# A change to a kernel

A Trainium2 kernel in raw Bass. Each change is traced through the code before it is run; then its result is given, and at the end why.

## The inputs

From the reference program:

~~~python
kernel_name = 'mk_flamingo_gated_d2_seqx_r4_70f2af'
~~~

The reference program's inputs, by name, type and shape:

~~~text
x: float32 [4, 512, 256]
ctx_1024: float32 [4, 64, 256]
mask_1x1xSxS2_ik0: int32 [1, 1, 512, 64]
g_xattn: float32 [2]
g_ffn: float32 [2]
L0_xattn_Wq: float32 [256, 256]
L0_xattn_Wk: float32 [256, 256]
L0_xattn_Wv: float32 [256, 256]
L0_xattn_Wo: float32 [256, 256]
L0_ffn_Wr: float32 [256, 8]
L0_ffn_br: float32 [8]
L0_ffn_W1: float32 [8, 256, 1024]
L0_ffn_b1: float32 [8, 1024]
L0_ffn_W2: float32 [8, 1024, 512]
L0_ffn_b2: float32 [8, 512]
L0_ffn_W3: float32 [8, 512, 256]
L0_ffn_b3: float32 [8, 256]
L1_xattn_Wq_w: float32 [256, 256]
L1_xattn_Wq_b: float32 [256]
L1_xattn_Wk_w: float32 [256, 256]
L1_xattn_Wk_b: float32 [256]
L1_xattn_Wv_w: float32 [256, 256]
L1_xattn_Wv_b: float32 [256]
L1_xattn_Wo_w: float32 [256, 256]
L1_xattn_Wo_b: float32 [256]
L1_ffn_gate_w: float32 [2, 256]
L1_ffn_w1: float32 [2, 256, 1024]
L1_ffn_b1: float32 [2, 1024]
L1_ffn_w2: float32 [2, 1024, 256]
L1_ffn_b2: float32 [2, 256]
L1_ffn_sw1: float32 [256, 1024]
L1_ffn_sb1: float32 [1024]
L1_ffn_sw2: float32 [1024, 256]
L1_ffn_sb2: float32 [256]
~~~

## The kernel

This version passes the check below. Parts that the changes do not touch are left out, as marked.

~~~python
import numpy as np
from contextlib import ExitStack
import concourse.bass as bass
from concourse import mybir
F32 = mybir.dt.float32
F32R = mybir.dt.float32r
BF16 = mybir.dt.bfloat16
I32 = mybir.dt.int32
ALU = mybir.AluOpType
ACT = mybir.ActivationFunctionType
AX = mybir.AxisListType
B, S, D = 4, 512, 256
KEYS = 64
HEADS = 16
HD = D // HEADS
P = 128
T = B * S
NT = T // P
TB = S // P
C = D // P
PAIRS = HEADS // 2
HPC = HEADS // C
E0, F1, F2 = 8, 1024, 512
E1, FH = 2, 1024
M1, M2, MH = F1 // P, F2 // P, FH // P
SLOT = 256
HALVES = SLOT // P
SLOTS0 = T // SLOT + E0 - 1
# ... lines 29 to 34 left out
BITS = 4
HIDDEN_BANKS = (2, 3, 6, 7)
# ... lines 37 to 51 left out
    for _ in range(3):
# ... lines 53 to 58 left out
def normalise_on_vector(nc, dve, mv, var, tmp, rstd, shift, step, q):
    count = 7 * q
# ... lines 61 to 89 left out
def sigmoid_attention(nc, k, io):
# ... lines 91 to 93 left out
    LAST = len(NORMS) - 1
# ... lines 95 to 97 left out
    with ctx:
        def sb(name, shape, dt=F32):
            return ctx.enter_context(nc.sbuf_tensor(f"a_{name}", shape, dt))
        def sem(name):
            k["spent"].append(nc.alloc_semaphore(name=f"a_{name}"))
            return k["spent"][-1]
        w_raw, ctx_raw = k["w_raw"], k["ctx_raw"]
# ... lines 105 to 109 left out
        vz = k["vz"]
        head = k["head"]
        ln_st, ln_mv, ln_var, ln_tmp, ln_rstd, ln_shift = head.tiles
        ln_half = sb("ln_half", [P, TB])
        last_tmp, last_step = sb("last_tmp", [P, TB]), sem("last_step")
        xq = sb("xq", [P, TB, D])
# ... lines 116 to 122 left out
        warm = sb("warm", [P, 1])
# ... lines 124 to 129 left out
        wh_ok, wl_ok, kp_done, kT_ok, odd_ok, kzh_ok, kzl_ok = (
            sem(n) for n in ("wh_ok", "wl_ok", "kp_done", "kT_ok", "odd_ok", "kzh_ok", "kzl_ok"))
        vp_done, vz_ok, vz0, kz0 = sem("vp_done"), sem("vz_ok"), sem("vz0"), sem("kz0")
# ... lines 133 to 138 left out
        y_done, y_used, lg_done, lg_ok = (sem(n) for n in ("y_done", "y_used", "lg_done", "lg_ok"))
# ... lines 140 to 150 left out
        ps = k["ps"]
        block = ctx.enter_context(nc.Block(no_gpsimd_drain=True))
        @block.sync
        def _(sp):
# ... lines 155 to 166 left out
            for scratch, done in (("xs0", z0_st), ("ys0", z_st), ("xs1", z_st), ("ys1", z_st)):
                rows = k[scratch].shape[0]
# ... lines 169 to 179 left out
        def _(pool):
# ... lines 181 to 249 left out
        def _(act):
# ... lines 251 to 342 left out
        def _(dve):
# ... lines 344 to 400 left out
            def place(b, bank):
# ... lines 402 to 453 left out
            for b in range(B):
                dve.wait_ge(vp_done, C * (b % C + 1))
                src = ps[:, 6 + b % C, b // C * D:(b // C + 1) * D].rearrange("p (j a d) -> p j a d", a=2, d=HD)
# ... lines 457 to 486 left out
        def _(pe):
# ... lines 488 to 497 left out
                        last = nc.tensor.transpose(ps[:, c, i * P:(i + 1) * P], xq[:, i, c * P:(c + 1) * P], k["ident"][:])
# ... lines 499 to 581 left out
                        last = nc.tensor.transpose(ps[:, 5, c * SLOT + t * P:c * SLOT + (t + 1) * P], ex[:, t, c * P:(c + 1) * P], k["ident"][:])
# ... lines 583 to 639 left out
class EarlySlot:
# ... lines 641 to 645 left out
        def sem(name):
            self.spent.append(nc.alloc_semaphore(name=name))
            return self.spent[-1]
        self.nc, self.ps = nc, k["ps"]
# ... lines 650 to 654 left out
        self.rows, self.h2 = k["xn"][:, HALVES:HALVES + C], k["xn"][:, TB:TB + M2]
        self.w1_ld, self.w2_ld, self.w3_ld, self.b_ld = (sem(n) for n in ("ew1_ld", "ew2_ld", "ew3_ld", "eb_ld"))
        self.done, self.gelu_ok, self.y_done, self.y_st = (sem(n) for n in ("eh_done", "eg_ok", "ey_done", "ey_st"))
# ... lines 658 to 695 left out
    def gelu(self, act, chunks):
        for m in chunks:
# ... lines 698 to 702 left out
            self.nc.scalar.activation(self.hidden(m), self.bank(m), ACT.Gelu, bias=self.be[:, m:m + 1]).then_inc(self.gelu_ok, 1)
class Head:
    AHEAD = 2
    NORMS = 2 * B
    def __init__(self, nc, k, sb, stack):
# ... lines 708 to 714 stand in the diff
        self.upto = sb("rows_upto", [P, self.AHEAD, E0])
# ... lines 716 to 719 left out
    def tiles(self):
        return self.st, self.mv, self.var, self.tmp, self.rstd, self.shift
    def gather(self, pool, b):
        for t in range(b * TB, (b + 1) * TB):
            pool.indirect_dma_start(out=self.k["xn"][:, t, :], out_offset=None, in_=self.k["ys0"],
                                    in_offset=bass.IndirectOffsetOnAxis(ap=self.k["back0"][:, t:t + 1], axis=0)).then_inc(self.yg_ok[b], 16)
# ... lines 726 to 757 left out
def softmax_attention(nc, k, io):
# ... lines 759 to 768 left out
    with ctx:
        def sb(name, shape, dt=F32):
            return ctx.enter_context(nc.sbuf_tensor(f"s_{name}", shape, dt))
        def sem(name):
            return ctx.enter_context(nc.semaphore(f"s_{name}"))
# ... lines 774 to 780 stand in the diff
        bo_hi, bo_lo, ones_r = sb("bo_hi", [P, D], F32R), sb("bo_lo", [P, D], F32R), sb("ones_r", [P, P], F32R)
        rw, rw_hi, rw_lo = sb("rw", [P, C, E1]), sb("rw_hi", [P, C, E1], F32R), sb("rw_lo", [P, C, E1], F32R)
        mask_i, cap = sb("mask_i", [P, TB, KEYS], I32), sb("cap", [P, TB, KEYS])
        sc = sb("sc", [P, 3, HEADS, KEYS])
# ... lines 785 to 798 left out
        y_done, y_used, lg_done, lg_ok = (sem(n) for n in ("y_done", "y_used", "lg_done", "lg_ok"))
        fb_ld, f1_ld, f2_ld = sem("fb_ld"), [sem(f"f1_ld{h}") for h in range(2)], [sem(f"f2_ld{h}") for h in range(2)]
        f1h_ok, f1l_ok, f2h_ok, f2l_ok = (sem(n) for n in ("f1h_ok", "f1l_ok", "f2h_ok", "f2l_ok"))
        u_hb, u_relu, u_hh, u_hl, u_y, u_used = (sem(n) for n in ("u_hb", "u_relu", "u_hh", "u_hl", "u_y", "u_used"))
# ... lines 803 to 808 stand in the diff
        @block.sync
        def _(sp):
            sp.wait_ge(bo0, 1)
            sp.dma_start(bo[0:1, :], io["bo"]).then_inc(c_ld, 16)
# ... lines 813 to 818 stand in the diff
                sp.dma_start(f32(sw1_lo(h)), k["fw"][0, E1, :, h * FH:(h + 1) * FH]).then_inc(f1_ld[h], 16)
# ... lines 820 to 823 left out
        def _(pool):
            nc.gpsimd.memset(bo[:], 0.0).then_inc(bo0, 1)
# ... lines 826 to 832 stand in the diff
            pool.wait_ge(yg_ok[2], 16 * TB)
            head.gather(pool, 3)
            for n in range(NT + 1):
                if n < NT:
                    pool.wait_ge(mx_ok, n + 1)
                    nc.gpsimd.tensor_tensor(sc[:, n % 3], sc[:, n % 3], top[:, n % 2, :, None].to_broadcast([P, HEADS, KEYS]),
                                            ALU.subtract).then_inc(sub_ok, 1)
                if 1 <= n < NT + 1:
                    pool.wait_ge(sum_ok, n)
                    nc.gpsimd.tensor_tensor(sc[:, (n - 1) % 3], sc[:, (n - 1) % 3],
                                            rden[:, (n - 1) % 2, :, None].to_broadcast([P, HEADS, KEYS]), ALU.mult).then_inc(nm_ok, 1)
# ... lines 844 to 852 left out
        def _(act):
# ... lines 854 to 925 left out
        def _(dve):
# ... lines 927 to 983 left out
            def weights_lo(w):
                nc.vector.tensor_tensor(w_lo[:, w], w_raw[:, 2 + w], f32(w_hi[:, w]), ALU.subtract).then_inc(wl_ok, 1)
# ... lines 986 to 991 stand in the diff
            nc.vector.tensor_copy(bo_hi[:], bo[:]).then_inc(cst_ok, 1)
# ... lines 993 to 996 left out
            nc.vector.tensor_copy(ones_r[:].rearrange("p (a n) -> p a n", a=2), cap[:, 0:1, :].to_broadcast([P, 2, KEYS])).then_inc(cst_ok, 1)
            dve.wait_ge(cst_ok, 6)
            nc.vector.tensor_scalar(cap[:], mask_i[:], 0.0, HUGE - MASKED, ALU.not_equal, ALU.mult).then_inc(cap_ok, 1)
            dve.wait_ge(cap_ok, 1)
# ... lines 1001 to 1006 stand in the diff
            head.add_rows(dve, 2)
# ... lines 1008 to 1042 left out
        def _(pe):
            def input_T(b):
                pe.wait_ge(n1_ok, b + 1)
                if b:
# ... lines 1047 to 1053 stand in the diff
                pe.wait_ge(wl_ok, WQ + 1)
                if b:
# ... lines 1056 to 1064 left out
            def scores(n):
# ... lines 1066 to 1070 left out
                t = slice(i * P, (i + 1) * P)
                for c in range(C):
                    last = mm3(nc, ps[:, 6 + c, :], qT_hi[:, b % 2, c, t], qT_lo[:, b % 2, c, t],
# ... lines 1074 to 1079 stand in the diff
                for j in range(PAIRS):
                    last = nc.tensor.transpose(ps[:, 4 + j // 4, (j % 4) * P:(j % 4 + 1) * P],
                                               sc[:, n % 3, 2 * j:2 * j + 2, :].rearrange("p h n -> p (h n)"), k["ident"][:])
# ... lines 1083 to 1131 left out
            def second_layer(u):
                pe.wait_ge(f2l_ok, 2)
                for t in range(HALVES):
# ... lines 1135 to 1138 left out
                    r = slice(t * P, (t + 1) * P)
                    for j in range(MH):
                        if t == 0:
                            pe.wait_ge(u_hl, u * MH + j + 1)
                        d = slice(j % 4 * D, (j % 4 + 1) * D)
# ... lines 1144 to 1149 stand in the diff
            scores(0)
            for n in range(TICKS):
# ... lines 1152 to 1195 left out
def routing_steps(nc, k, L, sb, sem):
    E = E1 if L else E0
    lg, pos, meta, xs = (k[f"{n}{L}"] for n in ("lg", "pos", "meta", "xs"))
# ... lines 1199 to 1203 left out
    if L:
        spare = k["lg0"][:].rearrange("p t e -> p (t e)").rearrange("p (n e t) -> p n e t", e=E, t=NT)
        tot, inside, upto = (spare[:, i] for i in range(3))
        place = spare[:, 3].rearrange("p e t -> p (e t)").rearrange("p (t e) -> p t e", e=E)
    else:
        tot, inside, upto = (sb(n, [P, E, NT])[:] for n in ("tot", "inside", "upto"))
        place = sb("place", [P, NT, E])[:]
# ... lines 1211 to 1217 left out
    word = sb("word", [P, E])
    posf = top
    chain_s, consts, oh_ok, pre_ok, pos_ok, scat, meta_ok = (
        sem(n) for n in ("r_chain", "consts", "oh_ok", "pre_ok", "pos_ok", "scat", "meta_ok"))
    if L:
        exp_step = sem("exp_step")
    ps = k["ps"]
# ... lines 1225 to 1292 left out
    def on_pe(pe):
        pe.wait_ge(oh_ok, 1)
        rows = oh_b[:].rearrange("p t e -> p (t e)")
# ... lines 1296 to 1298 left out
def slots_of(nc, eng, meta, e, most):
    word = eng.value_load(meta[0:1, bass.ds(e, 1)], min_val=0, max_val=(((E0 << BITS) + most) << BITS) + most)
# ... lines 1301 to 1305 left out
def experts_phase(nc, k, io):
    BL = M1 + M2
    UNIT_BITS = (E0 * T // P).bit_length() - 1
    ctx = ExitStack()
    with ctx:
        def sb(name, shape, dt=F32):
            return ctx.enter_context(nc.sbuf_tensor(f"e_{name}", shape, dt))
        def sem(name):
            k["early"].spent.append(nc.alloc_semaphore(name=f"e_{name}"))
            return k["early"].spent[-1]
        early = k["early"]
        w1_raw, w2_raw, w3_raw = early.w1, early.w2, early.w3
        head = k["head"]
# ... lines 1319 to 1327 left out
        RING = len(HIDDEN_BANKS)
# ... lines 1329 to 1331 left out
        warm = sb("warm", [P, 2])
        be, be_next = sb("be", [P, BL]), sb("be_next", [P, BL])
        be_ok = sem("be_ok")
        xg = sb("xg", [P, HALVES, D])
        gT_hi, gT_lo = sb("gT_hi", [P, C, SLOT], F32R), sb("gT_lo", [P, C, SLOT], F32R)
        h32 = sb("h32", [P, RING, SLOT])
        h_hi, h_lo = sb("h_hi", [P, BL, SLOT], F32R), sb("h_lo", [P, BL, SLOT], F32R)
        yo = k["xn"][:, 0:HALVES]
        b_ld, w1_ld, w3_ld, xg_ld = (sem(n) for n in ("b_ld", "w1_ld", "w3_ld", "xg_ld"))
        y_st = k["y0_st"]
        w1h_ok, w1l_ok, w2h_ok, w2l_ok, w3h_ok, w3l_ok = (sem(n) for n in ("w1h_ok", "w1l_ok", "w2h_ok", "w2l_ok", "w3h_ok", "w3l_ok"))
        gt_done, gh_ok, gl_ok, hb_done = (sem(n) for n in ("gt_done", "gh_ok", "gl_ok", "hb_done"))
        gelu_ok, hh_ok, hl_ok, y_done, y_used = (sem(n) for n in ("gelu_ok", "hh_ok", "hl_ok", "y_done", "y_used"))
        ps, meta, xs, ys = k["ps"], k["meta0"], k["xs0"], k["ys0"]
        LAST, UNITS, BLOCKS = B - 1, T // SLOT, T // P
# ... lines 1347 to 1350 left out
        slots, some, ends, seen, ones, word = (sb(n, [P, w]) for n, w in (
            ("r_slots", E0), ("r_some", E0), ("r_ends", E0 + 1), ("r_prior", E0 + 1), ("r_ones", E0), ("r_word", E0)))
        spare, count = sb("r_spare", [P, E0]), sb("r_count", [P, SLOTS0 + 1])
        past, rowf = sb("r_past", [P, SLOTS0 + 1, E0]), sb("r_rowf", [P, SLOTS0 + 1])
        rows = sb("r_rows", [1, SLOTS0 + 1], I32)
        skip, visit, visit_ok = sb("r_skip", [P, SLOTS0 + 1, E0]), sb("r_visit", [1, SLOTS0 + 1], I32), sem("visit_ok")
        rest, full, origin = sb("r_rest", [P, E0]), sb("r_full", [P, E0]), sb("r_start", [P, 2])
        counted, early_at, early_ok = sb("r_counted", [P, SLOTS0 + 1]), sb("r_early", [1, 1], I32), sem("early_ok")
        bounds, posy = sb("r_bounds", [P, E0]), sb("r_posy", [P, NT])
# ... lines 1360 to 1370 stand in the diff
        xu = sb("xu", [P, D])
        yu, hu, w1u = sb("yu", [P, D]), sb("hu", [P, BL, P]), sb("w1u", [P, M1, C, P])
        b3u, one = sb("b3u", [1, D]), sb("one", [1, P])
        u1_ld, u2_ld, u3_ld, ux_ld, ub3_ld = sem("u1_ld"), [sem(f"u2_ld{a}") for a in range(2)], sem("u3_ld"), sem("ux_ld"), sem("ub3_ld")
        ub1_ld, ub2_ld = sem("ub1_ld"), sem("ub2_ld")
# ... lines 1376 to 1392 stand in the diff
        UNIT_BANK = 1
        WORDS = (2 * SLOTS0 + 2 << UNIT_BITS) - 1
        def unit_word(eng, u):
            word = eng.value_load(words[0:1, bass.ds(u, 1)], min_val=0, max_val=WORDS)
            why = "the table is built with these bounds"
            block = nc.s_assert_within(eng.snap(word & ((1 << UNIT_BITS) - 1)), 0, E0 * BLOCKS - 1, skip_runtime_bounds_check_because=why)
            place = nc.s_assert_within(eng.snap(word >> UNIT_BITS), 0, 2 * SLOTS0 + 1, skip_runtime_bounds_check_because=why)
            return block, place
# ... lines 1401 to 1406 left out
        def _(sp):
            sp.wait_ge(meta_ok, 4)
            sp.wait_ge(early.done, M1)
            with sp.Fori(0, E0) as e:
                n0, n1, v = slots_of(nc, sp, meta, e, SLOTS0)
                with sp.If(n0 < n1):
# ... lines 1413 to 1418 left out
                    for h in range(2):
                        sp.wait_ge(w2l_ok, v * M2 + (h + 1) * M2 // 2)
                        cols = slice(h * M2 // 2, (h + 1) * M2 // 2)
                        sp.dma_start(w2_raw[:, cols], io["W2"][bass.ds(e * P, P), cols]).then_inc(w2_ld[h], 16)
                    sp.wait_ge(w3l_ok, v + 1)
                    sp.wait_ge(early.y_done, HALVES)
                    sp.dma_start(w3_raw[:], io["W3"][bass.ds(e * P, P)]).then_inc(w3_ld, 16)
# ... lines 1426 to 1429 left out
            sp.dma_start(be_next[:, M1:BL], io["b12"][:, M1:BL]).then_inc(b_ld, 16)
            for which in range(2):
                for f in range(E1 + 1):
                    if which and f == 0:
                        sp.wait_ge(w2l_ok, visits * M2 + M2)
                    if which and f == 1:
# ... lines 1436 to 1442 stand in the diff
            sp.dma_start(xu[:], xs[bass.ds(block * P, P), :]).then_inc(ux_ld, 16)
            units = unit_count(sp)
            with sp.Fori(0, units) as u:
                e = unit_expert(sp, u)
                ahead, _ = unit_word(sp, u + 1)
                sp.wait_ge(uhb_done, u * BL + M1)
# ... lines 1449 to 1454 stand in the diff
                    sp.dma_start(w2_raw[:, cols], io["W2"][bass.ds(e * P, P), cols]).then_inc(u2_ld[a], 16)
# ... lines 1456 to 1464 stand in the diff
            def bucket_of(s):
                block = pool.value_load(rows[0:1, bass.ds(s, 1)], min_val=0, max_val=E0 * UNITS)
                return xs[bass.ds(block * SLOT, SLOT), :].rearrange("(t p) d -> p t d", p=P)
            def result_in_front_of(s):
                place = pool.value_load(result_at[0:1, bass.ds(s, 1)], min_val=0, max_val=2 * SLOTS0 + 1)
                return ys[bass.ds(place * P, SLOT), :].rearrange("(t p) d -> p t d", p=P)
            def slot(s, e=None):
                pool.wait_ge(gt_done, s + 1)
                pool.dma_start(xg[:], bucket_of(s + 1)).then_inc(xg_ld, 16)
                pool.wait_ge(y_used, HALVES * s + HALVES)
                if e is not None:
                    pool.dma_start(b3e[:], io["b3"][:, bass.ds(e * D, D)]).then_inc(b3_ld, 16)
                pool.dma_start(result_in_front_of(s), yo).then_inc(y_st, 16)
            for j in range(BLOCKS):
                nc.gpsimd.memset(step[:, j:j + 1], float(j * P)).then_inc(consts, 1)
            nc.gpsimd.memset(ones[:], 1.0).then_inc(consts, 1)
            nc.gpsimd.memset(ends[:, 0:1], 0.0).then_inc(consts, 1)
            nc.gpsimd.memset(seen[:, 0:1], 0.0).then_inc(consts, 1)
            nc.gpsimd.memset(first[:, 0:1], 0.0).then_inc(consts, 1)
# ... lines 1484 to 1489 stand in the diff
            for j in range(SLOTS0 + 1):
                nc.gpsimd.memset(count[:, j:j + 1], float(j)).then_inc(consts, 1)
            pool.wait_ge(r_pos_ok, 1)
            for t in range(LAST * TB, NT):
                pool.indirect_dma_start(out=xs, out_offset=bass.IndirectOffsetOnAxis(ap=k["pos0"][:, t:t + 1], axis=0),
                                        in_=k["xn"][:, t, :], in_offset=None).then_inc(k["scat0"], 16)
            nc.clear_and_free_semaphores(k["spent"])
            nc.gpsimd.memset(warm[:], 0.0).then_inc(zero_ok, 1)
            e = pool.value_load(early.star[0:1, 0:1], min_val=0, max_val=E0 - 1)
            pool.dma_start(b3e[:], io["b3"][:, bass.ds(e * D, D)]).then_inc(b3_ld, 16)
            pool.wait_ge(rows_ok, 1)
# ... lines 1501 to 1503 left out
            nc.gpsimd.memset(yo, 0.0).then_inc(zero_ok, 1)
# ... lines 1505 to 1512 stand in the diff
                with pool.If(n0 < n1):
# ... lines 1514 to 1519 left out
            pool.wait_ge(y_used, HALVES * n1 + HALVES)
            pool.dma_start(result_in_front_of(n1), yo).then_inc(y_st, 16)
            pool.wait_ge(early_ok, 1)
            place = pool.value_load(early_at[0:1, 0:1], min_val=HALVES, max_val=2 * SLOTS0)
            pool.wait_ge(y_used, HALVES)
            pool.dma_start(ys[bass.ds(place * P, SLOT), :].rearrange("(t p) d -> p t d", p=P), early.y).then_inc(early.y_st, 16)
            pool.wait_ge(gate_ok, 1)
            pool.wait_ge(need_ok, 1)
            needs = [pool.value_load(meta[0:1, E0 + 3 + b:E0 + 4 + b], min_val=0, max_val=E0) for b in range(Head.AHEAD)]
# ... lines 1529 to 1535 stand in the diff
        @block.scalar
        def _(act):
            def slot(s, v=None):
                for m in range(BL):
                    act.wait_ge(hb_done, s * BL + m + 2)
                    act.wait_ge(hl_ok, s * BL + m + 1)
                    nc.scalar.activation(h32[:, m % RING], ps[:, HIDDEN_BANKS[m % RING], 0:SLOT], ACT.Gelu,
                                         bias=be[:, m:m + 1]).then_inc(gelu_ok, 1)
                    if v is not None and m in W2_AT:
# ... lines 1545 to 1547 left out
                        nc.scalar.activation(w2_hi[:, i], w2_raw[:, i], ACT.Copy).then_inc(w2h_ok, 1)
                    if v is not None and m == W3_AT:
                        act.wait_ge(w3_ld, 16 * v + 16)
                        act.wait_ge(y_done, (s + 1) * HALVES + 1)
                        nc.scalar.activation(w3_hi[:], w3_raw[:], ACT.Copy).then_inc(w3h_ok, 1)
                    if m == M1 - 1:
                        transposed(s + 1)
            def transposed(s):
                act.wait_ge(gt_done, s + 1)
# ... lines 1557 to 1563 stand in the diff
                    w = slice(h * Q1, (h + 1) * Q1)
                    nc.scalar.activation(w1_hi[:, w], w1_raw[:, w], ACT.Copy).then_inc(w1h_ok, 1)
            early.gelu(act, range(early.SPLIT, BL))
# ... lines 1567 to 1580 left out
                    first_weights(v + 1)
                act.end_ifs()
# ... lines 1583 to 1594 stand in the diff
                    if m == M1:
                        act.wait_ge(ub2_ld, 16 * u + 16)
                    act.wait_ge(uhb_done, u * BL + BL + m + 1)
                    nc.scalar.activation(hu[:, m], ps[:, HIDDEN_BANKS[m % RING], 0:P], ACT.Gelu,
# ... lines 1599 to 1609 stand in the diff
                dve.wait_ge(gh_ok, s + 1)
                nc.vector.tensor_tensor(gT_lo[:], ps[:, 0, :].rearrange("p (c n) -> p c n", c=C), f32(gT_hi[:]),
                                        ALU.subtract).then_inc(gl_ok, 1)
            def finish(s, loads):
                dve.wait_ge(b3_ld, 16 * loads)
                dve.wait_ge(y_st, 16 * s)
                for t in range(HALVES):
                    dve.wait_ge(y_done, HALVES * s + t + 2)
                    nc.vector.tensor_tensor(yo[:, t], ps[:, 4 + t, 0:D], b3e[:], ALU.add).then_inc(y_used, 1)
            def slot(s, v, first):
                for m in range(BL):
                    n = s * BL + m
                    dve.wait_ge(gelu_ok, n + 1 + RING)
                    nc.vector.tensor_copy(h_hi[:, m], h32[:, m % RING]).then_inc(hh_ok, 1)
                    dve.wait_ge(hh_ok, n + 1)
                    nc.vector.tensor_tensor(h_lo[:, m], h32[:, m % RING], f32(h_hi[:, m]), ALU.subtract).then_inc(hl_ok, 1)
# ... lines 1626 to 1677 left out
            nc.vector.tensor_copy(rows[:], rowf[0:1, :]).then_inc(rows_ok, 1)
# ... lines 1679 to 1681 left out
            nc.vector.tensor_scalar(result_at[:, 1:SLOTS0 + 2], rowf[0:1, :], float(HALVES), None, ALU.add).then_inc(rows_ok, 1)
# ... lines 1683 to 1687 left out
            link(nc.vector.tensor_scalar(word_u[:], count[:, 0:E0], float(BLOCKS), float(HALVES << UNIT_BITS), ALU.mult, ALU.add))
            link(nc.vector.scalar_tensor_tensor(out=word_u[:], in0=full[:], scalar=float(HALVES + (HALVES << UNIT_BITS)), in1=word_u[:],
                                                op0=ALU.mult, op1=ALU.add))
            link(nc.vector.scalar_tensor_tensor(out=word_u[:], in0=first[:, 0:E0], scalar=float(1 << UNIT_BITS), in1=word_u[:],
                                                op0=ALU.mult, op1=ALU.add))
# ... lines 1693 to 1702 stand in the diff
                                         bounds[:, None, :].to_broadcast([P, NT, E0]), ALU.is_ge))
            link(nc.vector.tensor_tensor(after[:], after[:], spare[:, None, :].to_broadcast([P, NT, E0]), ALU.mult))
# ... lines 1705 to 1707 left out
            nc.vector.tensor_copy(k["back0"][:], posy[:]).then_inc(rows_ok, 1)
# ... lines 1709 to 1731 left out
            with dve.Fori(0, E0) as e:
                n0, n1, v = slots_of(nc, dve, meta, e, SLOTS0)
                with dve.If(n0 < n1):
# ... lines 1735 to 1740 left out
                    dve.wait_ge(gelu_ok, n1 * BL + RING)
# ... lines 1742 to 1744 left out
            link(nc.vector.tensor_tensor(need[:], head.upto[:], early.gap[:, None, :].to_broadcast([P, Head.AHEAD, E0]), ALU.add))
            link(nc.vector.tensor_scalar(spare[:], slots[:], float(SLOT), None, ALU.mult))
            link(nc.vector.tensor_tensor(need[:], need[:], spare[:, None, :].to_broadcast([P, Head.AHEAD, E0]), ALU.is_gt))
            link(nc.vector.tensor_scalar(want[:], upto[:, 0:E0], 1.0, None, ALU.add))
# ... lines 1749 to 1755 stand in the diff
                                               ps[:, UNIT_BANK, m * B * KEYS:(m + 1) * B * KEYS].rearrange("p (b n) -> p b n", b=B),
                                               bk[:, m:m + 1], None, ALU.add)
            last.then_inc(kT_ok, 1)
            dve.wait_ge(kT_ok, 1)
# ... lines 1760 to 1772 stand in the diff
                    nc.vector.tensor_scalar(of_head(whole, h), by_head(f32(part)), k["head_rows"][:, h:h + 1], None, ALU.mult)
            head.add_rows(dve, 0)
            head.sums(dve, 0, 0)
            head.norm_chain(dve, 0)
            head.first_norm(dve)
            head.add_rows(dve, 1)
# ... lines 1779 to 1781 left out
        def _(pe):
# ... lines 1783 to 1789 left out
            def slot(s, v):
# ... lines 1791 to 1799 left out
                for m in range(M2):
# ... lines 1801 to 1808 left out
                    pe.wait_ge(w2l_ok, (v + 1) * M2 + m + 1)
# ... lines 1810 to 1816 left out
                pe.wait_ge(y_used, HALVES * s + 2)
                for j in range(M2):
                    pe.wait_ge(hl_ok, s * BL + M1 + j + 1 + RING)
                    for t in range(HALVES):
                        r = slice(t * P, (t + 1) * P)
                        last = mm3(nc, ps[:, 4 + t, 0:D], h_hi[:, M1 + j, r], h_lo[:, M1 + j, r], w3_hi[:, j], w3_lo[:, j], j == 0, j == M2 - 1)
                        if j == M2 - 1:
# ... lines 1824 to 1830 stand in the diff
            ranked, below, ones = ps[:, 1, 0:TB * E0].rearrange("p (t e) -> p t e", e=E0), k["below"][:], k["ones_b"][:]
# ... lines 1832 to 1835 left out
            for m in range(M2):
# ... lines 1837 to 1841 left out
            total = pe.value_load(meta[0:1, E0 + 1:E0 + 2], min_val=1, max_val=SLOTS0)
            with pe.Fori(0, total) as s:
                v = pe.value_load(visit[0:1, bass.ds(s, 1)], min_val=0, max_val=E0 - 1)
                slot(s, v)
            def transpose_unit(u):
                pe.wait_ge(ux_ld, 16 * u + 16)
                for c in range(C):
                    last = nc.tensor.transpose(ps[:, 0, c * P:(c + 1) * P], xu[:, c * P:(c + 1) * P], k["ident"][:])
# ... lines 1850 to 1868 stand in the diff
                pe.wait_ge(u1_ld, 16 * u + 16)
                for m in range(M1):
                    pe.wait_ge(ugelu_ok, u * BL + m + 1)
                    for c in range(C):
                        last = nc.tensor.matmul(ps[:, HIDDEN_BANKS[m % RING], 0:P], w1u[:, m, c], guT[:, c], start=c == 0, stop=c == C - 1)
                    last.then_inc(uhb_done, 1)
                transpose_unit(u + 1)
                for m in range(M2):
                    if m % (M2 // 2) == 0:
                        pe.wait_ge(u2_ld[m // (M2 // 2)], 16 * u + 16)
                    pe.wait_ge(ugelu_ok, u * BL + M1 + m + 1)
                    for j in range(M1):
                        if m == 0:
                            pe.wait_ge(ugelu_ok, u * BL + j + 1 + RING)
                        last = nc.tensor.matmul(ps[:, HIDDEN_BANKS[m % RING], 0:P], w2_raw[:, m, j], hu[:, j], start=j == 0, stop=j == M1 - 1)
                    last.then_inc(uhb_done, 1)
# ... lines 1885 to 1898 left out
                    last = nc.tensor.transpose(ps[:, c, i * P:(i + 1) * P], head.xq[:, i, c * P:(c + 1) * P], k["ident"][:])
            last.then_inc(head.t1_done, 1)
def last_ffn_phase(nc, k, io, out):
    FF = E1 + 1
    UNITS = T // SLOT
    PB = UNITS // B
    ctx = ExitStack()
    with ctx:
        def sb(name, shape, dt=F32):
            return ctx.enter_context(nc.sbuf_tensor(f"f_{name}", shape, dt))
        def sem(name):
            return ctx.enter_context(nc.semaphore(f"f_{name}"))
# ... lines 1911 to 1935 left out
        RING = len(HIDDEN_BANKS)
        h32 = k["vz"][:].rearrange("p b j d -> p b (j d)")
        h_hi, h_lo = sb("h_hi", [P, MH, SLOT], F32R), sb("h_lo", [P, MH, SLOT], F32R)
        chain_s = sem("chain")
        b_ld, wh_ok, wl_ok, xg_ld, y_st, got, x_ok, o_st = (
# ... lines 1941 to 1944 left out
        relu_ok, hh_ok, hl_ok, y_done, y_used = (sem(n) for n in ("relu_ok", "hh_ok", "hl_ok", "y_done", "y_used"))
        ps, meta, xs, ys = k["ps"], k["meta1"], k["xs1"], k["ys1"]
# ... lines 1947 to 1953 left out
        def _(sp):
# ... lines 1955 to 1965 left out
        def _(pool):
# ... lines 1967 to 1975 left out
            for e in range(E1):
                n0, n1, _ = slots_of(nc, pool, meta, e, SLOTS1)
# ... lines 1978 to 1992 left out
        def _(act):
# ... lines 1994 to 2013 left out
            for e in range(E1):
                n0, n1, _ = slots_of(nc, act, meta, e, SLOTS1)
# ... lines 2016 to 2023 left out
        def _(dve):
# ... lines 2025 to 2077 left out
            for e in range(E1):
                n0, n1, _ = slots_of(nc, dve, meta, e, SLOTS1)
# ... lines 2080 to 2102 left out
        def _(pe):
# ... lines 2104 to 2143 left out
            for e in range(E1):
                n0, n1, _ = slots_of(nc, pe, meta, e, SLOTS1)
# ... lines 2146 to 2152 left out
def build(nc, io, out):
    ctx = ExitStack()
    with ctx:
        def sb(name, shape, dt=F32):
            return ctx.enter_context(nc.sbuf_tensor(name, shape, dt))
        k = {
            "ps": ctx.enter_context(nc.psum_tensor("psum", [P, 8, 512], F32)),
            "x": sb("x_res", [P, NT, D]),
            "xn": sb("x_norm", [P, NT, D]),
            "ident": sb("ident", [P, P]),
# ... lines 2163 to 2165 left out
            "w_raw": sb("w_raw", [P, 4, C, D]), "ctx_raw": sb("ctx_raw", [P, C, B, KEYS]),
# ... lines 2167 to 2172 left out
        table = k["lg1"][:].rearrange("p t e -> p (t e)")
# ... lines 2174 to 2176 left out
        k["scat0"], k["y0_st"], k["yu_st"] = (ctx.enter_context(nc.semaphore(n)) for n in ("scat0", "y0_st", "yu_st"))
        k["wa_ld"], k["ctx_ld"] = (ctx.enter_context(nc.semaphore(n)) for n in ("wa_ld", "ctx_ld"))
        k["fw"] = nc.dram_tensor("fw", (2, E1 + 1, P, 2 * FH), F32, kind="Internal").ap()
        for n, rows in (("xs0", E0 * T + SLOT), ("ys0", (SLOTS0 + 2) * SLOT), ("xs1", (SLOTS1 + 1) * SLOT), ("ys1", (SLOTS1 + 1) * SLOT)):
            k[n] = nc.dram_tensor(n, (rows, D), F32, kind="Internal").ap()
        k["vz"] = sb("vz", [P, B, PAIRS, 2 * HD])
# ... lines 2183 to 2185 left out
        with ExitStack() as outer:
            def osb(name, shape, dt=F32):
                return outer.enter_context(nc.sbuf_tensor(name, shape, dt))
            k["zeros"] = osb("zeros", [P, 1024 // P * D])
            k["early"] = EarlySlot(nc, k, osb)
            with ExitStack() as inner:
                def isb(name, shape, dt=F32):
                    return inner.enter_context(nc.sbuf_tensor(name, shape, dt))
# ... lines 2194 to 2205 left out
def kernel(**inputs):
# ... lines 2207 to 2243 left out
    rows = "(b t p) d -> b p t d"
    io = dict(ap)
# ... lines 2246 to 2248 left out
        io[n] = ap[n].to_broadcast([P, ap[n].shape[1]])
    build(nc, io, out.rearrange(rows, b=B, p=P))
    r = run_bass_kernel_spmd(nc, [{f"in_{n}": v for n, v in arrays.items()}], core_ids=[0])
    return r.results[0]["out_0"].reshape(B, S, D)
~~~

## The check

Each version is built for the chip and then run in the instruction-level simulator with its race detector on. The run must end, and the outputs must be finite and agree with the reference within bounds. A version can fail by a data race, a semaphore race, a deadlock, NaN or inf, wrong values, a read of memory that it has not written, or a refusal by the build. The simulator fills memory that was never written with NaN and refuses most reads of bytes that still belong to an earlier tile.

## Change 1, to the kernel above

~~~diff
--- before.py
+++ after.py
@@ -708,7 +708,7 @@
         def sem(name):
             return stack.enter_context(nc.semaphore(f"h_{name}"))
         self.nc, self.k = nc, k
-        self.xq = k["w_raw"][:, 0:2].rearrange("p w c d -> p (w c) d")
+        self.xq = k["vz"][:].rearrange("p b j d -> p b (j d)")
         self.st, self.mv = sb("ln_st", [P, TB, 6]), sb("ln_mv", [P, self.NORMS, TB, 2])
         self.var, self.tmp = (sb(n, [P, TB]) for n in ("ln_var", "ln_tmp"))
         self.rstd, self.shift = (sb(n, [P, self.NORMS, TB]) for n in ("ln_rstd", "ln_shift"))
@@ -774,7 +774,7 @@
         kz_hi, kz_lo, vz, w_raw = k["kz_hi"], k["kz_lo"], k["vz"], k["w_raw"]
         w_hi, w_lo = sb("w_hi", [P, 2, C, D], F32R), sb("w_lo", [P, 2, C, D], F32R)
         head = k["head"]
-        ln_rstd, ln_shift, xq = head.rstd, head.shift, head.xq
+        ln_rstd, ln_shift, xq = head.rstd, head.shift, sb("xq", [P, TB, D])
         qT_hi, qT_lo = sb("qT_hi", [P, 2, C, S], F32R), sb("qT_lo", [P, 2, C, S], F32R)
         oT_hi, oT_lo = sb("oT_hi", [P, C, S], F32R), sb("oT_lo", [P, C, S], F32R)
         bq, bo = sb("bq", [P, C]), sb("bo", [P, D])
@@ -803,6 +803,10 @@
         WQ, WO = range(2)
         ps = k["ps"]
         gate, gate_ok = sb("gate", [P, 2]), sem("gate_ok")
+        bv, v_ld, twice_ok, vp_done, vz_ok = sb("bv", [P, D]), sem("v_ld"), sem("twice_ok"), sem("vp_done"), sem("vz_ok")
+        twice = sc[:, 2].rearrange("p h n -> p (h n)").rearrange("p (c b t n) -> p c b t n", c=C, b=B, t=2)
+        def value_rows(b):
+            return ps[:, 4 + b % 2, b // 2 * D:(b // 2 + 1) * D]
         CLD = 16 * 3
         sw1_hi, sw1_lo, sw2_hi, sw2_lo = k["sw1_hi"], k["sw1_lo"], k["sw2_hi"], k["sw2_lo"]
         block = ctx.enter_context(nc.Block(no_gpsimd_drain=True))
@@ -813,6 +817,7 @@
             sp.dma_start(mask_i[:], io["mask"]).then_inc(c_ld, 16)
             sp.dma_start(rw[:], io["rw"][1]).then_inc(c_ld, 16)
             sp.dma_start(bq[:], io["bq"]).then_inc(fb_ld, 16)
+            sp.dma_start(bv[:], io["bv"]).then_inc(v_ld, 16)
             sp.dma_start(k["fb1"][:], io["fb1"]).then_inc(fb_ld, 16)
             sp.wait_ge(xa_ok, 1)
             for h in range(2):
@@ -826,7 +831,7 @@
             nc.gpsimd.memset(gate[:], 0.0).then_inc(gate_ok, 1)
             pool.wait_ge(gate_ok, 1)
             units = pool.value_load(k["meta0"][0:1, E0 + 2:E0 + 3], min_val=1, max_val=E0)
-            pool.wait_ge(k["yu_st"], units * 16 + 16)
+            pool.wait_ge(k["yu_st"], units * 16 + 32)
             nc.gpsimd.tensor_tensor(gate[:, 1:2], gate[:, 0:1], gate[:, 0:1], ALU.add).then_inc(gate_ok, 1)
             pool.wait_ge(gate_ok, 2)
             head.gather(pool, 2)
@@ -986,6 +991,8 @@
             nc.vector.tensor_copy(w_hi[:, WQ], w_raw[:, 2 + WQ]).then_inc(wq_ok, 1)
             dve.wait_ge(wq_ok, 1)
             weights_lo(WQ)
+            nc.vector.tensor_copy(twice.rearrange("p c b t n -> p (c b) t n"), k["ctx_raw"][:].rearrange("p c b n -> p (c b) n")[:, :, None, :]
+                                  .to_broadcast([P, C * B, 2, KEYS])).then_inc(twice_ok, 1)
             transposed_lo(0, th1_ok, tl1_ok)
             dve.wait_ge(c_ld, CLD)
             nc.vector.tensor_copy(rw_hi[:], rw[:]).then_inc(cst_ok, 1)
@@ -1001,6 +1008,15 @@
             nc.vector.tensor_scalar(cap[:], cap[:], MASKED, None, ALU.add).then_inc(cap_ok, 1)
             dve.wait_ge(wh_ok, 1)
             weights_lo(WO)
+            dve.wait_ge(v_ld, 16)
+            dve.wait_ge(vp_done, B)
+            for b in range(B):
+                src = value_rows(b).rearrange("p (j a d) -> p j a d", a=2, d=HD)
+                for a in range(2):
+                    r = slice(a * KEYS, (a + 1) * KEYS)
+                    last = nc.vector.tensor_tensor(k["vz"][r, b, :, a * HD:(a + 1) * HD], src[r, :, a, :],
+                                                   bv[r, :].rearrange("p (j a d) -> p j a d", a=2, d=HD)[:, :, a, :], ALU.add)
+            last.then_inc(vz_ok, 1)
             dve.wait_ge(fb_ld, 32)
             q_lo(0)
             transposed_lo(1, th1_ok, tl1_ok)
@@ -1047,7 +1063,8 @@
                     pe.wait_ge(tl1_ok, b)
                 for c in range(C):
                     for i in range(TB):
-                        last = nc.tensor.transpose(ps[:, c, i * P:(i + 1) * P], xq[:, i, c * P:(c + 1) * P], k["ident"][:])
+                        rows = xq if b else head.xq
+                        last = nc.tensor.transpose(ps[:, c, i * P:(i + 1) * P], rows[:, i, c * P:(c + 1) * P], k["ident"][:])
                 last.then_inc(t1_done, 1)
             def q_proj(b):
                 pe.wait_ge(tl1_ok, b + 1)
@@ -1074,6 +1091,8 @@
                                kz_hi[:, b, c, :], kz_lo[:, b, c, :], True, True)
                 last.then_inc(s_done, 1)
             def probs_T(n):
+                if n == 0:
+                    pe.wait_ge(vz_ok, 1)
                 pe.wait_ge(nm_ok, n + 1)
                 if n:
                     pe.wait_ge(pc_ok, n)
@@ -1144,6 +1163,12 @@
                         last = mm3(nc, ps[:, 4 + t, 0:D], uh_hi[:, j, r], uh_lo[:, j, r],
                                    sw2_hi(j // 4)[:, d], sw2_lo(j // 4)[:, d], j == 0, j == MH - 1)
                     last.then_inc(u_y, 1)
+            pe.wait_ge(twice_ok, 1)
+            for b in range(B):
+                for c in range(C):
+                    last = nc.tensor.matmul(value_rows(b), twice[:, c, b].rearrange("p t n -> p (t n)"),
+                                            w_raw[:, 1, c, :], start=c == 0, stop=c == C - 1)
+                last.then_inc(vp_done, 1)
             q_proj(0)
             input_T(1)
             pe.wait_ge(cst_ok, 6)
@@ -1360,11 +1385,12 @@
         after, gone = sb("r_after", [P, NT, E0]), sb("r_gone", [P, NT])
         consts, r_link, r_oh_ok, r_ranked, r_pos_ok, meta_ok, rows_ok = (
             sem(n) for n in ("consts", "r_link", "r_oh_ok", "r_ranked", "r_pos_ok", "meta_ok", "rows_ok"))
-        CONSTS = BLOCKS + SLOTS0 + 1 + E0 + 8
+        CONSTS = BLOCKS + SLOTS0 + 1 + E0 + 9
         blocks, half, first, upto, word_u = (sb(n, [P, w]) for n, w in (
             ("r_blocks", E0), ("r_half", E0), ("r_first", E0 + 1), ("r_upto", E0 + 1), ("r_wordu", E0)))
         mine, theirs, wordf = sb("r_mine", [P, E0 + 2, E0]), sb("r_theirs", [P, E0 + 2, E0]), sb("r_wordf", [P, E0 + 2])
-        words, whose = (sb(n, [1, E0 + 2], I32) for n in ("r_words", "r_whose"))
+        shifted, whose = sb("r_words", [1, E0 + 3], I32), sb("r_whose", [1, E0 + 2], I32)
+        words = shifted[:, 1:]
         result_at = sb("r_result", [1, SLOTS0 + 2], I32)
         beu1, beu2 = sb("beu1", [P, M1]), sb("beu2", [P, M2])
         guT = sb("guT", [P, C, P])
@@ -1376,17 +1402,14 @@
         ut_done, ug_ok, uhb_done, ugelu_ok, uy_done, uy_used = (
             sem(n) for n in ("ut_done", "ug_ok", "uhb_done", "ugelu_ok", "uy_done", "uy_used"))
         kz_hi, kz_lo = k["kz_hi"], k["kz_lo"]
-        bk, bv = sb("bk", [P, C]), sb("bv", [P, D])
-        twice, twice_ok = hu[:, 0:M1].rearrange("p m n -> p (m n)").rearrange("p (c b t n) -> p c b t n", c=C, b=B, t=2), sem("twice_ok")
+        bk = sb("bk", [P, C])
         kT = xg[:].rearrange("p t d -> p (t d)")
         kT_hi, kT_lo = (t[:].rearrange("p c n -> p (c n)") for t in (gT_hi, gT_lo))
         need, want, needed = sb("r_need", [P, Head.AHEAD, E0]), sb("r_want", [P, E0]), sb("r_needed", [P, Head.AHEAD])
         gate, gate_ok, need_ok = sb("gate", [P, 2]), sem("gate_ok"), sem("need_ok")
-        kb_ld, kp_done, vp_done, kT_ok, kTh_ok, kTl_ok = (sem(n) for n in ("kb_ld", "kp_done", "vp_done", "kT_ok", "kTh_ok", "kTl_ok"))
+        kb_ld, kp_done, kT_ok, kTh_ok, kTl_ok = (sem(n) for n in ("kb_ld", "kp_done", "kT_ok", "kTh_ok", "kTl_ok"))
         def of_head(t, h):
             return t[:, :, :, h * KEYS:(h + 1) * KEYS].rearrange("p b c n -> p (b c) n")
-        def value_rows(b):
-            return ps[:, 4 + b % 2, b // 2 * D:(b // 2 + 1) * D]
         def by_head(t):
             return t.rearrange("p (m n) -> p m n", n=KEYS)
         yu_st = k["yu_st"]
@@ -1436,7 +1459,6 @@
                         sp.wait_ge(w3l_ok, visits + 1)
                     sp.dma_start(k["fw"][which, f], io["fw"][which, f]).then_inc(fw_st, 16)
             sp.dma_start(bk[:], io["bk"]).then_inc(kb_ld, 16)
-            sp.dma_start(bv[:], io["bv"]).then_inc(kb_ld, 16)
             sp.wait_ge(k["scat0"], 16 * NT)
             sp.wait_ge(rows_ok, 4)
             block, _ = unit_word(sp, 0)
@@ -1449,6 +1471,7 @@
                 sp.dma_start(w1u[:], io["W1"][bass.ds(e * P, P)]).then_inc(u1_ld, 16)
                 sp.wait_ge(uhb_done, u * BL + M1 + 1)
                 sp.dma_start(beu1[:], io["b12"][:, bass.ds(e * BL, M1)]).then_inc(ub1_ld, 16)
+                sp.dma_start(xu[:], xs[bass.ds(ahead * P, P), :]).then_inc(ux_ld, 16)
                 for a in range(2):
                     sp.wait_ge(uhb_done, u * BL + M1 + (a + 1) * M2 // 2)
                     cols = slice(a * M2 // 2, (a + 1) * M2 // 2)
@@ -1456,9 +1479,7 @@
                 sp.wait_ge(uy_done, u + 1)
                 sp.dma_start(w3_raw[:], io["W3"][bass.ds(e * P, P)]).then_inc(u3_ld, 16)
                 sp.dma_start(beu2[:], io["b12"][:, bass.ds(e * BL + M1, M2)]).then_inc(ub2_ld, 16)
-                sp.wait_ge(ut_done, u + 1)
                 sp.dma_start(b3u[:], io["b3"][0:1, bass.ds(e * D, D)]).then_inc(ub3_ld, 16)
-                sp.dma_start(xu[:], xs[bass.ds(ahead * P, P), :]).then_inc(ux_ld, 16)
             sp.wait_ge(fw_st, 16 * 2 * (E1 + 1))
         @block.gpsimd
         def _(pool):
@@ -1484,6 +1505,7 @@
             nc.gpsimd.memset(upto[:, 0:1], 0.0).then_inc(consts, 1)
             nc.gpsimd.memset(result_at[:], 0).then_inc(consts, 1)
             nc.gpsimd.memset(meta[:], 0).then_inc(consts, 1)
+            nc.gpsimd.memset(shifted[:, 0:1], 0).then_inc(consts, 1)
             nc.gpsimd.memset(one[:], 1.0).then_inc(consts, 1)
             for e in range(E0):
                 nc.gpsimd.memset(bounds[:, e:e + 1], float((e + 1) * T)).then_inc(consts, 1)
@@ -1505,8 +1527,6 @@
             pool.wait_ge(zero_ok, 2)
             pool.sem_inc(yu_st, 16)
             nc.gpsimd.memset(gate[:], 0.0).then_inc(gate_ok, 1)
-            nc.gpsimd.tensor_copy(twice.rearrange("p c b t n -> p (c b) t n"), k["ctx_raw"][:].rearrange("p c b n -> p (c b) n")[:, :, None, :]
-                                  .to_broadcast([P, C * B, 2, KEYS])).then_inc(twice_ok, 1)
             pool.wait_ge(meta_ok, 4)
             with pool.Fori(0, E0) as e:
                 n0, n1, v = slots_of(nc, pool, meta, e, SLOTS0)
@@ -1529,7 +1549,7 @@
             pool.wait_ge(y_st, n1 * 16 + 16)
             pool.wait_ge(early.y_st, 16)
             for b in range(Head.AHEAD):
-                pool.wait_ge(yu_st, needs[b] * 16 + 16)
+                pool.wait_ge(yu_st, needs[b] * 16 + 32)
                 nc.gpsimd.tensor_tensor(gate[:, 1:2], gate[:, 0:1], gate[:, 0:1], ALU.add).then_inc(gate_ok, 1)
                 pool.wait_ge(gate_ok, b + 2)
                 head.gather(pool, b)
@@ -1557,7 +1577,6 @@
                 nc.scalar.activation(gT_hi[:], ps[:, 0, :].rearrange("p (c n) -> p c n", c=C), ACT.Copy).then_inc(gh_ok, 1)
             act.sem_inc(gelu_ok, RING)
             act.sem_inc(ugelu_ok, RING)
-            act.sem_inc(uy_used, 1)
             def first_weights(v):
                 act.wait_ge(w1_ld, 16 * v + 16)
                 for h in range(1, W1Q):
@@ -1583,12 +1602,20 @@
             def unit_transposed(u):
                 act.wait_ge(ut_done, u + 1)
                 nc.scalar.activation(guT[:], ps[:, 0, 0:C * P].rearrange("p (c n) -> p c n", c=C), ACT.Copy).then_inc(ug_ok, 1)
+            def result_before(u):
+                word = act.value_load(shifted[0:1, bass.ds(u, 1)], min_val=0, max_val=WORDS)
+                place = nc.s_assert_within(act.snap(word >> UNIT_BITS), 0, 2 * SLOTS0 + 1, skip_runtime_bounds_check_because="the table is built with these bounds")
+                act.wait_ge(uy_done, u + 1)
+                act.wait_ge(yu_st, 16 * u + 16)
+                nc.scalar.activation(yu[:], ps[:, UNIT_BANK, 0:D], ACT.Copy).then_inc(uy_used, 1)
+                act.wait_ge(uy_used, u + 1)
+                act.dma_start(ys[bass.ds(place * P, P), :], yu[:]).then_inc(yu_st, 16)
             unit_transposed(0)
             act.wait_ge(rows_ok, 4)
+            act.wait_ge(y_st, 16)
             units = unit_count(act)
+            nc.scalar.activation(warm[:, 1:2], warm[:, 0:1], ACT.Gelu)
             with act.Fori(0, units) as u:
-                _, place = unit_word(act, u)
-                nc.scalar.activation(warm[:, 1:2], warm[:, 0:1], ACT.Gelu)
                 for m in range(BL):
                     if m == 0:
                         act.wait_ge(ub1_ld, 16 * u + 16)
@@ -1599,11 +1626,9 @@
                                          bias=beu1[:, m:m + 1] if m < M1 else beu2[:, m - M1:m - M1 + 1]).then_inc(ugelu_ok, 1)
                     if m == M1 - 1:
                         unit_transposed(u + 1)
-                act.wait_ge(uy_done, u + 2)
-                act.wait_ge(yu_st, 16 * u + 16)
-                nc.scalar.activation(yu[:], ps[:, UNIT_BANK, 0:D], ACT.Copy).then_inc(uy_used, 1)
-                act.wait_ge(uy_used, u + 2)
-                act.dma_start(ys[bass.ds(place * P, P), :], yu[:]).then_inc(yu_st, 16)
+                    if m == RING - 1:
+                        result_before(u)
+            result_before(units)
         @block.vector
         def _(dve):
             def transposed(s):
@@ -1693,10 +1718,10 @@
             link(nc.vector.tensor_tensor(mine[:], count[:, 0:E0 + 2, None].to_broadcast([P, E0 + 2, E0]),
                                          upto[:, None, 0:E0].to_broadcast([P, E0 + 2, E0]), ALU.is_equal))
             link(nc.vector.tensor_tensor(mine[:], mine[:], half[:, None, :].to_broadcast([P, E0 + 2, E0]), ALU.mult))
-            for of_e, table in ((word_u[:], words), (count[:, 0:E0], whose)):
+            for of_e, table in ((word_u[:], words), (count[:, 0:E0], whose[:])):
                 link(nc.vector.tensor_tensor(theirs[:], mine[:], of_e[:, None, :].to_broadcast([P, E0 + 2, E0]), ALU.mult))
                 link(nc.vector.tensor_reduce(wordf[:], theirs[:], AX.X, ALU.add))
-                nc.vector.tensor_copy(table[:], wordf[0:1, :]).then_inc(rows_ok, 1)
+                nc.vector.tensor_copy(table, wordf[0:1, :]).then_inc(rows_ok, 1)
             link(nc.vector.tensor_scalar(spare[:], blocks[:], -1.0, float(BLOCKS), ALU.mult, ALU.add))
             link(nc.vector.tensor_copy(posy[:], k["pos0"][:]))
             link(nc.vector.tensor_tensor(after[:], posy[:, :, None].to_broadcast([P, NT, E0]),
@@ -1749,7 +1774,7 @@
             link(nc.vector.tensor_tensor(need[:], need[:], want[:, None, :].to_broadcast([P, Head.AHEAD, E0]), ALU.mult))
             link(nc.vector.tensor_reduce(needed[:], need[:], AX.X, ALU.max))
             nc.vector.tensor_copy(meta[0:1, E0 + 3:E0 + 3 + Head.AHEAD], needed[0:1, :]).then_inc(need_ok, 1)
-            dve.wait_ge(kb_ld, 32)
+            dve.wait_ge(kb_ld, 16)
             dve.wait_ge(kp_done, 1)
             for m in range(C):
                 last = nc.vector.tensor_scalar(kT.rearrange("p (b c n) -> p b c n", b=B, c=C)[:, :, m, :],
@@ -1760,13 +1785,6 @@
             nc.vector.tensor_copy(kT_hi, kT).then_inc(kTh_ok, 1)
             dve.wait_ge(kTh_ok, 1)
             nc.vector.tensor_tensor(kT_lo, kT, f32(kT_hi), ALU.subtract).then_inc(kTl_ok, 1)
-            dve.wait_ge(vp_done, B)
-            for b in range(B):
-                src = value_rows(b).rearrange("p (j a d) -> p j a d", a=2, d=HD)
-                for a in range(2):
-                    r = slice(a * KEYS, (a + 1) * KEYS)
-                    nc.vector.tensor_tensor(k["vz"][r, b, :, a * HD:(a + 1) * HD], src[r, :, a, :],
-                                            bv[r, :].rearrange("p (j a d) -> p j a d", a=2, d=HD)[:, :, a, :], ALU.add)
             dve.wait_ge(kTl_ok, 1)
             for whole, part in ((kz_hi, kT_hi), (kz_lo, kT_lo)):
                 for h in range(HPC):
@@ -1824,7 +1842,7 @@
                             last.then_inc(y_done, 1)
             pe.sem_inc(hb_done, 1)
             pe.sem_inc(y_done, HALVES + 1)
-            pe.sem_inc(uhb_done, BL)
+            pe.sem_inc(uhb_done, M1)
             pe.sem_inc(uy_done, 1)
             early.first_layer(pe, range(early.SPLIT, M1))
             pe.wait_ge(r_oh_ok, 1)
@@ -1850,19 +1868,14 @@
                 last.then_inc(ut_done, 1)
             pe.wait_ge(gl_ok, total + 1)
             transpose_unit(0)
+            pe.wait_ge(ut_done, 1)
+            pe.sem_inc(uhb_done, M2)
             pe.wait_ge(k["wa_ld"], 32)
             for m in range(C):
                 for c in range(C):
                     last = nc.tensor.matmul(ps[:, UNIT_BANK, m * B * KEYS:(m + 1) * B * KEYS], k["w_raw"][:, 0, c, m * P:(m + 1) * P],
                                             k["ctx_raw"][:, c].rearrange("p b n -> p (b n)"), start=c == 0, stop=c == C - 1)
             last.then_inc(kp_done, 1)
-            pe.wait_ge(y_used, HALVES * total + HALVES)
-            pe.wait_ge(twice_ok, 1)
-            for b in range(B):
-                for c in range(C):
-                    last = nc.tensor.matmul(value_rows(b), twice[:, c, b].rearrange("p t n -> p (t n)"),
-                                            k["w_raw"][:, 1, c, :], start=c == 0, stop=c == C - 1)
-                last.then_inc(vp_done, 1)
             units = unit_count(pe)
             with pe.Fori(0, units) as u:
                 pe.wait_ge(ug_ok, u + 1)
~~~

### Trace

1. The hunks, in order.
- Head: `xq` moves from `w_raw[:, 0:2]` onto `k["vz"]`.
- Softmax: own `xq`; new `bv`, `v_ld`, `twice_ok`, `vp_done`, `vz_ok`; `twice` on `sc[:, 2]`; `value_rows` on banks 4 and 5.
- SP loads `bv`. Pool's wait on `yu_st` rises to `units * 16 + 32`.
- DVE builds `twice`, later adds bias into `vz`; `input_T` picks its source; `probs_T(0)` waits `vz_ok`; PE runs the value matmuls first.
- Experts: `CONSTS` +1, `shifted`/`words`; `bv`, `twice` and value work removed; `kb_ld` 16.
- SP: the `xu` load moves up, the `ut_done` wait goes. Pool: memset of `shifted`, `twice` copy removed, waits +32.
- ACT: `result_before(u)` replaces the store at the unit's end; `uy_used` preset removed; wait on `y_st`; warm Gelu hoisted.
- DVE: table copy takes APs; value additions removed. PE: `uhb_done` preset split into M1 and M2.

2. Shapes of the aliases. `vz` is [P, 4, 8, 32], so the rearranged `xq` is [P, 4, 256], equal to [P, TB, D]. `sc[:, 2]` has 16·64 = 1024 elements, and `twice` needs 2·4·2·64 = 1024. Both fit.

3. Unit results, counted. `pool.sem_inc(yu_st, 16)` gives 16. `result_before(0)` waits `uy_done >= 1` (preset by PE) and `yu_st >= 16`, then stores: 32. For u = 1 it waits 32 and stores unit 0: 48. `result_before(units)` ends at 16·units + 32, which is the new softmax wait. A `need` of n names units through n-1, stored by call n, reaching 16n + 32. The counts agree.

4. Where does call 0 store? `shifted[0]` is memset to 0, so place is 0 and `ys` rows 0 to 127 receive junk. Pool's first `result_in_front_of(0)` also targets place 0, since `result_at` starts at zero. `act.wait_ge(y_st, 16)` orders them: the next `yo` store needs `y_used` from `finish`, which waits `y_st >= 16 * s`, so two stores do not share the count. For call u, `shifted[u]` is `words[u-1]`, the previous unit's place. Index u+1 of `words` reaches at most 8 of 0 to 9 when E0 = 8. `CONSTS` gains the one memset.

5. Bank 1 in call 0. The source is `ps[:, UNIT_BANK, 0:D]`, filled by the key matmuls (512 columns), so nothing unwritten is read. ACT gets there at m = 3 of unit 0, after `uhb_done` from inside PE's loop, behind the key matmuls. DVE's read into `kT` comes after `kp_done`. Does anything order DVE's reads and ACT's read of bank 1? No printed line does. The Trainium skill's PSUM page counts read against read on one bank and quadrant as a collision if simultaneous. ACT has four hidden chunks and a weight load in front, while DVE needs only `kp_done`, so overlap is possible but not certain. PE's lines before the third layer are left out.

6. Is `xu` overwritten too early? BL = 12, M1 = 8. Load for u = 0 waits `uhb_done >= 9`; PE gives 8 first, then M2 = 4 only after `pe.wait_ge(ut_done, 1)`, hence after transpose 0. For u = 1 it waits 21 = 12 + 9, the first second-layer increment of unit 0, issued after `transpose_unit(1)`. The TensorE page states that matmuls complete in program order. Unit 0's `transpose_unit(1)` waits `ux_ld >= 32`, and SP issued that at 9: no cycle. `b3u` keeps `wait_ge(uy_done, u + 1)`, so unit u-1 has finished with it.

7. Does ACT's third-layer handshake hold? Call u increments `uy_used` to u+1 only after reading the bank, so the removed preset is replaced by call 0. `uy_done` reaches u+1 when unit u-1 finishes, which PE does without needing call u. No cycle appears.

8. Value matmuls in softmax. DVE writes `twice` after `weights_lo(WQ)`, PE waits `twice_ok`. `w_raw[:, 1]` is no longer overwritten by Head. Banks 4 and 5 take four groups of 256 columns, each closed before the next opens in its bank, so a later start flag clears no open sum. DVE waits `vp_done >= 4` before reading, and transposes into those banks wait `vz_ok`. `sc[:, 2]` is first refilled for n = 2, after PE's later score increments. PE starts with these matmuls, so DVE's wait has a source.

9. Is overwriting `vz` ordered with Head's transposes? Those are earlier PE instructions than the value matmuls, so `vp_done` covers them. If `input_T(0)` were called after this it would read the wrong bytes; the printed lines call `input_T(1)` there.

10. Who writes every byte of `vz` before it is used? The additions write `k["vz"][r, b, :, a * HD:(a + 1) * HD]`. For a = 0: partitions 0 to 63, columns 0 to 15 of each pair. For a = 1: partitions 64 to 127, columns 16 to 31. The other half, partitions 0 to 63 columns 16 to 31 and partitions 64 to 127 columns 0 to 15, is not written here. `probs_T` puts two heads, 2 × 64 keys, on 128 partitions, so a pair's [128, 32] operand must hold zeros in that half, or head 2j's probabilities meet columns of head 2j+1.

11. Where do those zeros come from? Before the change, the names `vz0` and `vz_ok` in sigmoid attention point to a clearing there, and experts wrote only the same diagonal blocks, so the zeros survived. A clear inside softmax would have erased the values experts had placed. Now `head.first_norm(dve)` in experts fills `head.xq`, which is all of [P, 4, 256] in `vz`, with normalised rows of batch 0. No changed line clears it afterwards.

12. Consequence. For every pair, batch and token the off-diagonal half holds normalised activations of order one, finite. Head 2j's output gains the sum over the 64 keys of head 2j+1's probabilities times those activations. The exact value matmul lines are left out, but the transposed output `oT_hi` [P, C, S] and 16-wide heads fit only the paired 32-column form: output partitions start at multiples of 32 as the TensorE page requires of tile positions.

13. Space: softmax gains 4 KiB for `xq` and 1 KiB for `bv`; the total cannot be formed from the printed lines.

14. Weighing. The lost zeros act on every schedule and give finite errors in the softmax attention output. The unordered ACT and DVE reads of bank 1 are only possible, and a space refusal is unsupported. The forecast is wrong values.

Verdict before the run: it gives wrong values (chance of passing: 9 in 100).

### Result

The version failed with a data race.

~~~text
PsumBankConflict: PSUM bank conflict (core 0): DVE READ(psum) and the earlier Activation READ(psum) both use PSUM bank 1, partitions 0-31, and nothing orders them: the earlier instruction is Activation instruction #216 and engine DVE is only synchronized with Activation instructions through #209.
Prior Instruction I-2474 : ACT Activation wait:S[yu_st]>=R[Activation_tmp_2436] out=[dt.float32@e_yu_set:[[256, 128], [1, 256]]] in=[dt.float32@psum_set+512:[[4096, 128], [1, 256]], 0, 1, 0] func=ActivationFunctionType.Copy  update:S[e_uy_used]++1
Current Instruction I-3018 : DVE TensorScalarPtr wait:S[e_kp_done]>=1 out=[dt.float32@e_xg_set:[[512, 128], [128, 4], [1, 64]]] in=[dt.float32@psum_set+512:[[4096, 128], [1, 256]], dt.float32@e_bk_set:[[2, 128], [1, 1]]] op0=AluOpType.add reverse0=False op1=AluOpType.bypass reverse1=False apply_transpose=False is_tensor_scalar_addr=False is_scalar_tensor_tensor=False is_tensor_tensor_scan=False negate_second_output=False 
~~~

## Trying a fix

Step 5 found it: Activation #216 copies bank 1, DVE I-3018 reads it for `kT`; DVE is synchronized only through #209. ACT needs a wait on `kT_ok`, whose increment follows both DVE reads. Steps 10 and 11 found the zeros lost from `vz`; these need restoring after `vp_done`.

~~~diff
--- before.py
+++ after.py
@@ -1011,4 +1011,6 @@
             dve.wait_ge(v_ld, 16)
             dve.wait_ge(vp_done, B)
+            nc.vector.memset(k["vz"][:], 0.0).then_inc(vz_ok, 1)
+            dve.wait_ge(vz_ok, 1)
             for b in range(B):
                 src = value_rows(b).rearrange("p (j a d) -> p j a d", a=2, d=HD)
@@ -1093,5 +1095,5 @@
             def probs_T(n):
                 if n == 0:
-                    pe.wait_ge(vz_ok, 1)
+                    pe.wait_ge(vz_ok, 2)
                 pe.wait_ge(nm_ok, n + 1)
                 if n:
@@ -1614,4 +1616,5 @@
             act.wait_ge(rows_ok, 4)
             act.wait_ge(y_st, 16)
+            act.wait_ge(kT_ok, 1)
             units = unit_count(act)
             nc.scalar.activation(warm[:, 1:2], warm[:, 0:1], ACT.Gelu)
~~~

DVE reaches `kT_ok` without any unit result, so the ACT wait adds no cycle and orders both reads of bank 1. The clear follows Head's transposes through `vp_done`, and the additions follow it through `vz_ok`, which now ends at 2, the count `probs_T(0)` awaits. No space is added. The remaining risk is a second fault in left-out softmax lines, such as another use of banks 4 and 5, so a pass is likely, not certain. Chance of passing: 77 in 100.

The patched version passed the check.

The run confirms only that the version with both additions, the clear and the wait, passes; it was not run on a chip. The bank 1 race is cured, with more order than needed: `act.wait_ge(kT_ok, 1)` stands before the unit loop, so unit 0's first Gelus also wait for the key additions, where only the copy in `result_before` has to. The clear of `vz` was not tested alone and is not proven necessary. The forecast that DVE reaches `kT_ok` without a unit result rests partly on left-out lines.

## Why change 1 failed

The rule is in the message and in the Trainium skill's PSUM page: two engines on one bank and quadrant at once collide, reads included. The check asks for an order between the two reads, and in call 0 neither `uy_done >= 1`, met by PE's preset, nor `yu_st >= 16`, met by Pool's `sem_inc`, follows VectorE's read.

Before the change, ScalarE read the bank after `act.wait_ge(uy_done, u + 2)`, hence after unit 0's result; what held that result behind the key reads is in left-out lines.

On a chip, real overlap would raise the error and could corrupt the keys.

The trace in hindsight. Step 5 had the pair and the missing order, but then said "overlap is possible but not certain". Step 14 ranked it "only possible". The unchecked assumption was that the race check needs overlap in time; the message faults the pair because "nothing orders them", so the missing wait was enough, however unlikely the overlap. Step 5 also said "DVE needs only `kp_done`", passing over `dve.wait_ge(kb_ld, 16)` and the `need` and `want` chain printed before it, which VectorE must finish first; the message has ScalarE's read as the earlier one.

The finding of steps 10 to 12, normalised rows left in the off-diagonal half of `vz`, comes later in the program, and neither run shows it: the first stopped at the race, and the patched version clears `vz` before the additions. Step 11 inferred the earlier clearing of `vz` from names alone, though the alias of `head.xq` onto `vz` and the call of `head.first_norm(dve)` are printed (its body is left out).

To carry over. When a change moves a PSUM access earlier in a pipeline, list every other engine's access to that bank in the same 32-partition quadrants, reads included, and find the wait or chain of waits that orders each; a pair with none already fails this check, before any question of how likely the overlap is.
